# A change to a kernel

A Trainium2 kernel in raw Bass. Each change is traced through the code before it is run; then its result is given, and at the end why.

## The inputs

From the reference program:

~~~python
kernel_name = 'mk_seq_postln_d1_jaxref_r4_feef26'
_drawn_inputs = setup_inputs
def setup_inputs(seed: int=0):
    np.random.seed(seed)
    _w = jnp.asarray
    def _L0_attn_setup():
        import jax, jax.numpy as jnp
        import numpy as np
        B, N, C = (8, 1024, 256)
        key = jax.random.key(seed)
        k1, k2, k3 = jax.random.split(key, 3)
        x = jax.random.normal(k1, (B, N, C), dtype=jnp.float32)
        w_qkv = jax.random.normal(k2, (3 * C, C), dtype=jnp.float32) * C ** (-0.5)
        w_conv1 = jax.random.normal(k3, (C,), dtype=jnp.float32) * C ** (-0.5)
        return {'x': x, 'w_qkv': w_qkv, 'w_conv1': w_conv1}
    _L0_attn_in = _L0_attn_setup()
    def _L0_ffn_setup():
        import jax, jax.numpy as jnp
        import numpy as np
        D = 256
        H = 192
        E = 8
        K = 2
        NS = 2
        ROUTE_SCALE = 1.0
        def _gated_mlp(x, w1, w2):
            h = x @ w1.T
            y, g = jnp.split(h, 2, axis=-1)
            return y * jax.nn.silu(g) @ w2.T
        key = jax.random.key(seed)
        ks = jax.random.split(key, 6)
        s = 0.02
        return {'x': jax.random.normal(ks[0], (2, 256, D), jnp.float32), 'gate_w': jax.random.normal(ks[1], (E, D), jnp.float32) * s, 'W1': jax.random.normal(ks[2], (E, 2 * H, D), jnp.float32) * s, 'W2': jax.random.normal(ks[3], (E, D, H), jnp.float32) * s, 'Ws1': jax.random.normal(ks[4], (2 * NS * H, D), jnp.float32) * s, 'Ws2': jax.random.normal(ks[5], (D, NS * H), jnp.float32) * s}
    _L0_ffn_in = _L0_ffn_setup()
    _d = {'L0_attn_x': _L0_attn_in['x'], 'L0_attn_w_qkv': _L0_attn_in['w_qkv'], 'L0_attn_w_conv1': _L0_attn_in['w_conv1'], 'L0_ffn_gate_w': _L0_ffn_in['gate_w'], 'L0_ffn_W1': _L0_ffn_in['W1'], 'L0_ffn_W2': _L0_ffn_in['W2'], 'L0_ffn_Ws1': _L0_ffn_in['Ws1'], 'L0_ffn_Ws2': _L0_ffn_in['Ws2']}
    _x0 = _d['L0_attn_x']
    _d['L0_attn_x'] = jax.random.normal(jax.random.fold_in(jax.random.key(seed), 1), (2, 2048, 256), dtype=_x0.dtype)
    del _x0
    return _d
def setup_inputs(seed=0):
    import zlib
    import numpy as np
    out = dict(_drawn_inputs(seed))
    spreads = {}
    factors = {'L0_ffn_gate_w': 8.0,
     'L0_ffn_W1': 8.0,
     'L0_ffn_W2': 8.0,
     'L0_ffn_Ws1': 2.875,
     'L0_ffn_Ws2': 2.794}
    for name, (base, spread) in spreads.items():
        noise = np.random.default_rng([zlib.crc32(name.encode()), seed]).standard_normal(out[name].shape)
        drawn = base * np.exp(spread * noise) if base else spread * noise
        out[name] = jnp.asarray(drawn.astype(out[name].dtype))
    for name, factor in factors.items():
        out[name] = (out[name] * factor).astype(out[name].dtype)
    return out
~~~

## The kernel

This version passes the check below. Parts that the changes do not touch are left out, as marked.

~~~python
from contextlib import ExitStack
import numpy as np
import concourse.bass as bass
import concourse.mybir as mybir
F32 = mybir.dt.float32
F32R = mybir.dt.float32r
I32 = mybir.dt.int32
ALU = mybir.AluOpType
ACT = mybir.ActivationFunctionType
AX = mybir.AxisListType
RMAX = bass.bass_isa.ReduceOp.max
RADD = bass.bass_isa.ReduceOp.add
P = 128
B, N, C = 2, 2048, 256
TB = N // P
NT = B * TB
KC = C // P
E, K, H = 8, 2, 192
F = 2 * H
HS = 384
MC = HS // P
G = 4
GT = G * P
NG = NT // G
NP = NG // 2
EPS = 1e-5
SCALE = float(C) ** -0.5
CAP = B * N + P
BLOCKS = (K * B * N + E * (P - 1)) // P
NBK = -(-BLOCKS // 4) * 4
# ... lines 31 to 40 stand in the diff
        def sem(name):
            return ctx.enter_context(nc.semaphore(name))
        def pair(name):
            return [sem(f"{name}_even"), sem(f"{name}_odd")]
        xs = sb("xs", [P, NT, C])
        w1hi, w1lo = (sb(f"w1{n}", [P, E, KC, F], F32R) for n in ("hi", "lo"))
        w2hi, w2lo = (sb(f"w2{n}", [P, E, C], F32R) for n in ("hi", "lo"))
# ... lines 48 to 54 stand in the diff
        stage = sb("stage", [P, 2, 3072])
        bxhi, bxlo = ([sb(f"bx{n}{i}", [P, KC, P], F32R) for i in range(2)] for n in ("hi", "lo"))
        bhhi = [sb(f"bhhi{i}", [P, 2, P], F32R) for i in range(2)]
        bhlo = [sb(f"bhlo{i}", [P, P], F32R) for i in range(2)]
# ... lines 59 to 65 left out
        agent = sb("agent", [P, B, TB])
        tok = sb("tok", [P, B, TB])
        tok2 = sb("tok2", [P, B, TB])
        lv = sb("lv", [P, B, TB])
        att = sb("att", [P, C])
        small = sb("small", [P, B, 8])
        bst = sb("bst", [P, G, 6])
        mv = sb("mv", [P, NT, 2])
        rstd = sb("rstd", [P, NT])
        rn = sb("rn", [P, 3, TB])
        fmv = sb("fmv", [P, G, 2])
# ... lines 77 to 100 stand in the diff
        wq = mix[:, 0, :].rearrange("p (k c) -> p k c", k=KC)
        wv = mix[:, 1, :].rearrange("p (k c) -> p k c", k=KC)
# ... lines 103 to 117 stand in the diff
        agentf = agent[:].rearrange("p b t -> p (b t)")
        lvf = lv[:].rearrange("p b t -> p (b t)")
        bank_x, bank_y, bank_h, bank_t = banks[0:2], banks[2:4], banks[4:6], banks[6:8]
        s_x = [sem(f"x_loaded{n}") for n in range(2 * B)]
        s_wq, s_wkv, s_gate = sem("wq_loaded"), sem("wkv_loaded"), sem("gate_loaded")
        s_raw = [sem(f"raw_loaded{n}") for n in range(5)]
        s_whi, s_wlo, s_gset = sem("weights_hi"), sem("weights_lo"), sem("gate_split")
        s_mem, s_set = sem("cleared"), sem("constants")
        s_pad = sem("padding_written")
        s_dve, s_pe, s_act, s_pool = sem("att_vector"), sem("att_tensor"), sem("att_scalar"), sem("att_pool")
        s_ag, s_lv, s_add, s_stat, s_agg = sem("agent"), sem("token_logits"), sem("att_added"), sem("ln1_sums"), sem("ln1_stats")
        s_x2, s_xtp, s_xhi, s_xt = sem("x2"), sem("x2t_psum"), sem("x2t_hi"), sem("x2t")
        s_lg, s_sh, s_ex, s_m = sem("logits"), sem("logits_shifted"), sem("exps"), sem("chosen")
        s_pos, s_slot, s_sc = sem("positions"), sem("slots"), pair("scattered")
        (s_lsum, s_lmax, s_esum, s_rcp, s_score, s_top8, s_idx, s_sel, s_place, s_tmp) = (
            sem(f"route_{n}") for n in ("logits", "max", "sum", "reciprocal", "scores", "top8", "index", "masks",
                                        "places", "terms"))
        s_h = [sem(f"hidden_psum{m}") for m in range(MC)]
        s_sg = [sem(f"silu{m}") for m in range(MC)]
        s_pr = [sem(f"product{m}") for m in range(MC)]
        s_hhi = [sem(f"hidden_hi{m}") for m in range(MC)]
        s_ht = sem("hidden")
        s_z = [sem(f"shared_psum{u}") for u in range(2)]
        s_zev = [sem(f"shared_added{u}") for u in range(2)]
# ... lines 142 to 153 stand in the diff
        s_fin, s_out, s_tick = sem("ln2_ready"), pair("out_stored"), sem("wait_taken")
        block = ctx.enter_context(nc.Block())
        NEWTON = ("std_rcp", "square", "times_var", "newton", "rstd")
        DVE = ["tok_shift0", "tok_shift1", "g0", "max0", "tok_rcp0", "tok_rcp1", "tok0", "tok1", "sum_rcp0", "att0", "g1",
               "col0", "lmax0", "lneg0", "psum_rcp0", "max1", "sum_rcp1", "att1", "col1", "lmax1", "lneg1", "psum_rcp1",
               "s0", *(n + "0" for n in NEWTON), "s1", *(n + "1" for n in NEWTON)]
        PE = ["g0", "logits0", "g1", "col0", "r0", "logits1", "col1", "r1", "s0", "value0", "s1", "value1"]
        SCALAR = ["tok_exp0", "tok_exp1", "exp0", "p0", "exp1", "p1", "std0", "value1", "std1"]
# ... lines 162 to 170 left out
        def sl(start, size=1):
            return slice(start, start + size) if isinstance(start, int) else bass.ds(start, size)
        def groups(eng, body):
            for n in (1, 2):
                body(n, (n - 1) % 2)
            with eng.Fori(2, NP) as i:
                body(eng.snap(2 * i - 1), 0)
                body(eng.snap(2 * i), 1)
            for n in (NG - 1, NG):
                body(n, (n - 1) % 2)
        def later(n, by=1):
            return not isinstance(n, int) or n > by
        def more(n):
            return not isinstance(n, int) or n < NG
        def nth(n, of, k):
            return (n - 1) * of + k + 1
        def blocks(eng, step, each_four=None):
            def static(j):
                def at(d):
                    b = j + d
                    return (b // 2 + 1, b % 2, b // 4 + 1, b % 4) if 0 <= b < NBK else None
                return at
            for j in range(-AHEAD, 8):
                step(static(j))
            with eng.Fori(2, NBK // 4 - 1) as i:
# ... lines 196 to 198 left out
                def count(times, off):
# ... lines 200 to 208 left out
        def pad_regions(eng, experts):
            eng.wait_ge(s_mem, 2)
            eng.wait_ge(s_ends, 1)
            for e in experts:
                r = eng.value_load(zrow[0:1, e:e + 1], min_val=0, max_val=ROWS - P)
                eng.dma_start(rows_in[bass.ds(r, P), :], clear[:]).then_inc(s_pad, 16)
# ... lines 215 to 228 left out
        def _(sp):
            sp.dma_start(wq, w_qkv[0:C].rearrange("(k p) c -> p k c", p=P)).then_inc(s_wq, 16)
            sp.dma_start(wcol[:], w_conv).then_inc(s_wq, 16)
            for n in range(2 * B):
                half = slice(n % 2 * TB // 2, (n % 2 + 1) * TB // 2)
                sp.dma_start(xs[:, n * TB // 2:(n + 1) * TB // 2, :],
                             x[n // 2].rearrange("(p j) c -> p j c", j=TB)[:, half, :]).then_inc(s_x[n], 16)
            sp.dma_start(wkvt, w_kv_t.rearrange("(k p) c -> p k c", p=P)).then_inc(s_wkv, 16)
            sp.dma_start(wv, w_qkv[2 * C:3 * C].rearrange("(k p) c -> p k c", p=P)).then_inc(s_wkv, 16)
            sp.dma_start(gatef[:], gate_t.rearrange("(k p) e -> p k e", p=P)).then_inc(s_gate, 16)
            sp.dma_start(RAW[0][:, 0:S1].rearrange("p (k f) -> p k f", k=KC),
                         ws1_t.rearrange("(k p) f -> p k f", p=P)).then_inc(s_raw[0], 16)
            sp.dma_start(RAW[0][:, S1:].rearrange("p (m c) -> p m c", m=MC),
                         ws2_t.rearrange("(m p) c -> p m c", p=P)).then_inc(s_raw[0], 16)
            for n in range(2):
                if n == 1:
                    sp.wait_ge(s_whi, SPLIT[0])
                    sp.wait_ge(s_wlo, SPLIT[0])
                for e in range(4):
                    sp.dma_start(RAW[1 + n].rearrange("p (e k f) -> p e k f", e=4, k=KC)[:, e],
                                 w1_t[4 * n + e].rearrange("(k p) f -> p k f", p=P)).then_inc(s_raw[1 + n], 16)
            sp.wait_ge(s_whi, SPLIT[1])
            sp.wait_ge(s_wlo, SPLIT[1])
            sp.dma_start(RAW[3].rearrange("p (e c) -> p e c", e=E),
                         w2_t[:, 0:P].rearrange("e p c -> p e c")).then_inc(s_raw[3], 16)
            sp.wait_ge(s_whi, SPLIT[2])
            sp.wait_ge(s_wlo, SPLIT[2])
            for n in range(2):
                sp.dma_start(RAW[4][n * HR:(n + 1) * HR].rearrange("p (e c) -> p e c", e=E),
                             w2_t[:, P:H].rearrange("e p c -> p e c")).then_inc(s_raw[4], 16)
            sp.wait_ge(s_mem, 2)
            for n in range(IDLE):
                sp.dma_start(rows_in[E * CAP + n * P:E * CAP + (n + 1) * P, :], clear[:]).then_inc(s_pad, 16)
            pad_regions(sp, range(0, E // 2))
            for n in range(2):
                sp.wait_ge(s_sc[n], 16 * K * G * NP)
            sp.wait_ge(s_pad, 16 * (IDLE + E))
            sp.wait_ge(s_tbl, 1)
            sp.wait_ge(s_whi, SPLIT[4])
            sp.wait_ge(s_wlo, SPLIT[4])
# ... lines 269 to 292 stand in the diff
        def _(pool):
            pool.memset(ones[:], 1.0).then_inc(s_mem, 1)
            pool.memset(ident[:], 0.0)
# ... lines 296 to 302 stand in the diff
            pool.affine_select(out=tri[:], in_=tri[:], compare_op=ALU.is_gt, fill=0.0, base=0,
                               pattern=[[1, P]], channel_multiplier=-1)
# ... lines 305 to 310 stand in the diff
                for m, (dst, src) in enumerate(LO[n]):
                    pool.wait_ge(s_whi, SPLIT[n])
                    pool.tensor_tensor(dst, src, HI[n][m][0].bitcast(F32), ALU.subtract).then_inc(s_wlo, 1)
            for n in range(3):
                low(n)
            for b in range(B):
# ... lines 317 to 321 left out
            for q in range(NG):
                pool.wait_ge(s_slot, q + 1)
                for t in range(G):
                    for k in range(K):
# ... lines 326 to 342 stand in the diff
                act.wait_ge(s_raw[n], 16 * dmas)
                for dst, src in HI[n]:
                    act.activation(dst, src, ACT.Copy).then_inc(s_whi, 1)
            def channel_exp(b):
# ... lines 347 to 349 left out
                act.activation(att[:], banks[2][:, b * C:(b + 1) * C], ACT.Exp, bias=small[:, b, 0:1],
# ... lines 351 to 355 left out
            def std(b):
                act.wait_ge(s_agg, NP * (b + 1))
                act.activation(rn[:, 0, :], mv[:, b * TB:(b + 1) * TB, 1], ACT.Sqrt, bias=epst[:]).then_inc(s_act, 1)
            high(0, 2)
            for b in range(B):
# ... lines 361 to 371 left out
            def rows_hi(n):
                if later(n):
# ... lines 374 to 377 left out
            def group(n, par):
# ... lines 379 to 381 left out
                for m in range(MC):
                    buf = (par + m) % 2
                    act.wait_ge(s_h[m], n)
                    act.activation(sg[buf], banks[5 + 2 * buf][:], ACT.Silu).then_inc(s_sg[m], 1)
                    if m == 0 and later(n):
                        act.wait_ge(s_z[1], n - 1)
                    act.wait_ge(s_pr[m], n)
                    act.activation(hthi[:, m, :], prod[buf], ACT.Copy).then_inc(s_hhi[m], 1)
                if more(n):
                    rows_hi(n + 1)
                    if isinstance(n, int) and n == 2:
# ... lines 393 to 397 left out
            act.activation(att[:], banks[3][:, C:2 * C], ACT.Copy).then_inc(s_act, 1)
# ... lines 399 to 401 left out
            def step(at):
                if rows := at(1):
                    c, par, _, _ = rows
                    act.wait_ge(s_bxp[par], c)
                    act.activation(bxhi[par][:].rearrange("p k t -> p (k t)"), bank_x[par][:, 0:C],
                                   ACT.Copy).then_inc(s_bxhi[par], 1)
                if now := at(0):
                    c, par, _, _ = now
                    act.wait_ge(s_bh[par], c)
                    act.activation(bsg[par], bank_h[par][:, H:F], ACT.Silu).then_inc(s_bsg[par], 1)
                if hidden := at(-1):
                    c, par, _, _ = hidden
                    act.wait_ge(s_bhp[par], c)
                    act.activation(bhhi[par][:].rearrange("p k t -> p (k t)"), bank_t[par][:, 0:2 * P],
                                   ACT.Copy).then_inc(s_bhhi[par], 1)
                if result := at(-2):
# ... lines 418 to 424 stand in the diff
            with act.Fori(1, NG + 1) as n:
                act.wait_ge(s_var, n)
                act.activation(frn[:, 0, :], fmv[:, :, 1], ACT.Sqrt, bias=epst[:]).then_inc(s_std, 1)
        @block.tensor
        def _(pe):
            pe.wait_ge(s_wq, 32)
            pe.wait_ge(s_dve, 1)
            for k in range(KC):
                mm = pe.matmul(banks[0][:, 0:C], wide[:, 0, k * P:(k + 1) * P], wq[:, k, :],
                               start=(k == 0), stop=(k == KC - 1))
            mm.then_inc(s_pe, 1)
            def weighted_sum(bank, b, weight):
                for k in range(KC):
                    for t in range(TB):
                        mm = pe.matmul(bank[:, 8 * b + k:8 * b + k + 1], xs[:, b * TB + t, k * P:(k + 1) * P],
                                       weight[:, b, t:t + 1], start=(t == 0), stop=(t == TB - 1))
                return mm
            def with_matrix(row, spread, matrix):
                for k in range(KC):
                    mm = pe.matmul(row, spread[:, k * P:(k + 1) * P], matrix(k), start=(k == 0), stop=(k == KC - 1))
                return mm
            def channel_sums(b):
                pe.wait_ge(s_ag, TB * (b + 1))
                weighted_sum(banks[1], b, agent).then_inc(s_pe, 1)
            def channel_logits(b):
                pe.wait_ge(s_dve, dve(b, "g"))
                pe.wait_ge(s_wkv, 32)
                with_matrix(banks[2][:, b * C:(b + 1) * C], wide[:, 1 + b], lambda k: wkvt[:, k, 0:C]).then_inc(s_pe, 1)
            def column_and_r(b):
# ... lines 454 to 459 left out
                with_matrix(banks[4][:, b * C:(b + 1) * C], wide[:, 1 + b], lambda k: wv[:, k, :]).then_inc(s_pe, 1)
# ... lines 461 to 463 left out
            def value(b, row, spread):
                pe.wait_ge(s_dve, dve(b, "s"))
                with_matrix(row, spread, lambda k: wkvt[:, k, C:2 * C]).then_inc(s_pe, 1)
# ... lines 467 to 484 left out
            def places(n):
# ... lines 486 to 491 left out
                pe.matmul(banks[2][:, 64:64 + G * E].rearrange("p (t e) -> p t e", t=G), ones[:],
                          seen[:].unsqueeze(1).broadcast_to([P, G, E]), start=False, stop=True).then_inc(s_pos, 1)
            def group(n, par):
# ... lines 495 to 504 left out
                for m in range(MC):
                    buf = (par + m) % 2
                    if m == 2:
                        pe.wait_ge(s_pr[0], n)
                    elif later(n):
                        pe.wait_ge(s_pr[m + 1], n - 1)
                        if m == 0:
                            pe.wait_ge(s_zev[0], n - 1)
# ... lines 513 to 522 left out
                else:
                    pe.wait_ge(s_slot, NG)
                    pe.matmul(banks[2][:, 128:128 + E], ones[:], seen[:], start=True, stop=True).then_inc(s_cnt, 1)
                pe.wait_ge(s_pr[1], n)
                for u, bank in enumerate((banks[4 + 2 * (1 - par)], banks[3])):
                    if u == 1 and later(n):
                        pe.wait_ge(s_zev[1], n - 1)
# ... lines 530 to 542 left out
            pe.wait_ge(s_tbl, 1)
            pe.wait_ge(s_zev[1], NG)
# ... lines 545 to 555 left out
            def step(at):
                if rows := at(1):
                    c, par, quad, buf = rows
                    pe.wait_ge(s_ld[buf], 16 * quad)
# ... lines 560 to 562 left out
                if now := at(0):
                    c, par, _, buf = now
# ... lines 565 to 577 left out
                if result := at(-2):
                    c, par, _, buf = result
                    e = expert(c, par, (buf + 2) % 4)
                    pe.wait_ge(s_bht[par], c)
                    if not (isinstance(c, int) and c == 1):
                        pe.wait_ge(s_byev[par], c - 1)
# ... lines 584 to 588 left out
                    mm.then_inc(s_by[par], 1)
            blocks(pe, step, load_experts)
        @block.vector
        def _(vec):
            def spread(dst, col, scale):
                for k in range(KC):
                    ins = vec.tensor_scalar(dst[:, k * P:(k + 1) * P], ones[:], col[:, k:k + 1], scale, ALU.mult, ALU.mult)
                return ins
            vec.wait_ge(s_wq, 32)
            vec.wait_ge(s_mem, 1)
            spread(wide[:, 0, :], wcol, 1.0).then_inc(s_dve, 1)
            def dots(row, dst, b, done):
                for t in range(b * TB, (b + 1) * TB):
                    if t % (TB // 2) == 0:
                        vec.wait_ge(s_x[t // (TB // 2)], 16)
# ... lines 604 to 607 left out
            def tok_shift(b):
                vec.wait_ge(s_ag, TB * (b + 1))
                vec.tensor_tensor(tok2[:, b, :], agent[:, b, :], agent[:, b, :], ALU.subtract).then_inc(s_dve, 1)
            def spread_sums(b):
                vec.wait_ge(s_pe, pe_at(b, "g"))
                spread(wide[:, 1 + b, :], banks[1][:, 8 * b:8 * b + KC], SCALE).then_inc(s_dve, 1)
# ... lines 614 to 617 left out
            def channel_softmax(b):
# ... lines 619 to 621 left out
                vec.tensor_scalar(att[0:1, :], att[0:1, :], small[0:1, b, 7:8], None, ALU.mult).then_inc(s_dve, 1)
            def spread_column(b):
                vec.wait_ge(s_pe, pe_at(b, "col"))
                spread(wide[:, 1 + b, :], banks[3][:, 8 * b:8 * b + KC], 1.0).then_inc(s_dve, 1)
            def token_logits(b):
                vec.wait_ge(s_pe, pe_at(b, "r"))
                dots(banks[4][:, b * C:(b + 1) * C], lvf, b, s_lv)
                vec.wait_ge(s_lv, TB * (b + 1))
                vec.tensor_reduce(small[:, b, 2:3], lv[:, b, :], AX.X, ALU.max).then_inc(s_dve, 1)
                vec.wait_ge(s_pool, pool_at(b, "max"))
                vec.tensor_scalar(small[:, b, 4:5], small[:, b, 3:4], -1.0, None, ALU.mult).then_inc(s_dve, 1)
# ... lines 633 to 638 left out
            def add_attention(g, row):
                for t in range(g * G, (g + 1) * G):
                    ins = vec.scalar_tensor_tensor(xs[:, t, :], row, tokf[:, t:t + 1], xs[:, t, :], ALU.mult, ALU.add)
                ins.then_inc(s_add, 1)
                vec.wait_ge(s_add, g + 1)
                for t in range(G):
                    ins = vec.bn_stats(bst[:, t, :], xs[:, g * G + t, :])
                ins.then_inc(s_stat, 1)
                vec.wait_ge(s_stat, g + 1)
                for t in range(G):
                    ins = vec.bn_aggr(mv[:, g * G + t, :], bst[:, t, :])
                ins.then_inc(s_agg, 1)
            def inverse_std(b):
# ... lines 652 to 655 left out
                vec.tensor_tensor(rn[:, 2, :], rn[:, 1, :], rn[:, 1, :], ALU.mult).then_inc(s_dve, 1)
                vec.wait_ge(s_dve, dve(b, "square"))
                vec.scalar_tensor_tensor(rn[:, 2, :], var, EPS, rn[:, 2, :], ALU.add, ALU.mult).then_inc(s_dve, 1)
                vec.wait_ge(s_dve, dve(b, "times_var"))
                vec.tensor_scalar(rn[:, 2, :], rn[:, 2, :], -0.5, 1.5, ALU.mult, ALU.add).then_inc(s_dve, 1)
                vec.wait_ge(s_dve, dve(b, "newton"))
                vec.tensor_tensor(rstd[:, b * TB:(b + 1) * TB], rn[:, 1, :], rn[:, 2, :], ALU.mult).then_inc(s_dve, 1)
                vec.wait_ge(s_dve, dve(b, "rstd"))
            vec.wait_ge(s_pe, 1)
            for b in range(B):
                dots(banks[0][:, 0:C], agentf, b, s_ag)
# ... lines 667 to 670 left out
            vec.tensor_tensor(gate[:, :, 1, :], gatef[:], gate[:, :, 0, :].bitcast(F32), ALU.subtract).then_inc(s_gset, 1)
            spread_sums(0)
            channel_max(0)
            for b in range(B):
                vec.wait_ge(s_act, act_at(b, "tok_exp"))
                vec.reciprocal(tok2[:, b, :], tok[:, b, :]).then_inc(s_dve, 1)
            for b in range(B):
                vec.wait_ge(s_dve, dve(b, "tok_rcp"))
                vec.tensor_tensor(tok[:, b, :], tok[:, b, :], tok2[:, b, :], ALU.mult).then_inc(s_dve, 1)
# ... lines 680 to 687 left out
            spread_value(0, wide[:, 1])
            vec.wait_ge(s_pe, pe_at(0, "value"))
            for g in range(NP):
                add_attention(g, banks[6][:, 0:C])
            inverse_std(0)
            vec.wait_ge(s_set, 1)
            def normalise(n, par):
                tile = (n - 1) * G if isinstance(n, int) else vec.snap((n - 1) * G)
# ... lines 696 to 702 stand in the diff
                for k in range(KC):
# ... lines 704 to 710 stand in the diff
                vec.wait_ge(s_lsum, n)
                vec.tensor_reduce(r4[:, 0], rt[:, 0], AX.X, ALU.max).then_inc(s_lmax, 1)
                vec.wait_ge(s_lmax, n)
                vec.tensor_tensor(rt[:, 1], rt[:, 0], r4[:, 0].unsqueeze(2).broadcast_to([P, G, E]),
                                  ALU.subtract).then_inc(s_sh, 1)
                vec.wait_ge(s_ex, n)
                vec.tensor_reduce(r4[:, 1], rt[:, 2], AX.X, ALU.add).then_inc(s_esum, 1)
                vec.wait_ge(s_esum, n)
                vec.reciprocal(r4[:, 2], r4[:, 1]).then_inc(s_rcp, 1)
                vec.wait_ge(s_rcp, n)
                vec.tensor_tensor(rt[:, 3], rt[:, 2], r4[:, 2].unsqueeze(2).broadcast_to([P, G, E]),
                                  ALU.mult).then_inc(s_score, 1)
                vec.wait_ge(s_score, n)
                vec.sem_inc(s_tick, 1)
                for t in range(G):
                    ins = vec.max(m8[:, t, :], rt[:, 3, t, :])
                ins.then_inc(s_top8, 1)
                vec.wait_ge(s_top8, n)
                vec.sem_inc(s_tick, 1)
                for t in range(G):
                    ins = vec.max_index(i8[:, t, :], m8[:, t, :], rt[:, 3, t, :])
                ins.then_inc(s_idx, 1)
                vec.tensor_copy(top[:, sl(tile, G), :], m8[:, :, 0:K])
                vec.wait_ge(s_idx, n)
                for k in range(K):
# ... lines 736 to 742 stand in the diff
                vec.wait_ge(s_pos, n)
                vec.tensor_tensor(rt[:, 8], banks[2][:, 64:64 + G * E].rearrange("p (t e) -> p t e", t=G),
                                  ebase[:].unsqueeze(1).broadcast_to([P, G, E]), ALU.add).then_inc(s_place, 1)
                vec.tensor_reduce(rt[:, 4, 0, :], rt[:, 7].rearrange("p t e -> p e t"), AX.X, ALU.add)
                vec.wait_ge(s_place, n)
                for k in range(K):
                    ins = vec.tensor_tensor(rt[:, 5 + k], rt[:, 5 + k], rt[:, 8], ALU.mult)
                ins.then_inc(s_tmp, 1)
                vec.wait_ge(s_tmp, n)
                vec.tensor_tensor(seen[:], seen[:], rt[:, 4, 0, :], ALU.add)
                for k in range(K):
                    with nc.allow_low_precision(reason="row numbers below 2**24: exact"):
                        ins = vec.tensor_reduce(slot[:, sl(tile, G), k:k + 1], rt[:, 5 + k], AX.X, ALU.add)
                ins.then_inc(s_slot, 1)
            steps = [0]
            def table(ins):
# ... lines 759 to 772 stand in the diff
                vec.memset(unit, 1.0)
                table(vec.tensor_copy(count, banks[2][:, 128:128 + E]))
                vec.tensor_tensor(zrow[:], count[0:1, :], ebase[0:1, :], ALU.add).then_inc(s_ends, 1)
                table(vec.tensor_tensor(over, thr[:].unsqueeze(1).broadcast_to([P, E, NT]),
# ... lines 777 to 794 stand in the diff
                    table(vec.scalar_tensor_tensor(pack[:], pack[:], float(E), near[k], ALU.mult, ALU.add))
# ... lines 796 to 802 stand in the diff
                        slots(n, tile)
                    vec.wait_ge(s_sg[m], n)
                    vec.tensor_tensor(prod[buf], banks[4 + 2 * buf][:], sg[buf], ALU.mult).then_inc(s_pr[m], 1)
                    vec.wait_ge(s_hhi[m], n)
                    vec.tensor_tensor(htlo[:, m, :], prod[buf], hthi[:, m, :].bitcast(F32), ALU.subtract).then_inc(s_ht, 1)
                    if m == 0 and more(n):
                        if isinstance(n, int) and n == 1:
# ... lines 810 to 814 left out
                    block_table()
                for u, bank in enumerate((banks[4 + 2 * (1 - par)], banks[3])):
                    if isinstance(n, int) and n <= 2:
                        vec.wait_ge(s_act, act_at(1, "value"))
# ... lines 819 to 838 stand in the diff
                    vec.wait_ge(s_bxhi[par], c)
                    vec.tensor_tensor(bxlo[par][:].rearrange("p k t -> p (k t)"), bank_x[par][:, 0:C],
                                      bxhi[par][:].rearrange("p k t -> p (k t)").bitcast(F32),
                                      ALU.subtract).then_inc(s_bx[par], 1)
                if now := at(0):
                    c, par, _, _ = now
                    vec.wait_ge(s_bsg[par], c)
                    vec.tensor_tensor(bprod[par][:, 0:H], bank_h[par][:, 0:H], bsg[par], ALU.mult)
                    vec.tensor_tensor(bprod[par][:, H:2 * P], bank_h[par][:, P:H], bsg[par][:, P:H],
                                      ALU.mult).then_inc(s_bpr[par], 1)
                if hidden := at(-1):
                    c, par, _, _ = hidden
                    vec.wait_ge(s_bhhi[par], c)
                    vec.tensor_tensor(bhlo[par][:], bank_t[par][:, 0:P], bhhi[par][:, 0, :].bitcast(F32), ALU.subtract)
                    vec.tensor_tensor(bhhi[par][HR:P, 1, :], bank_t[par][HR:P, P:2 * P],
                                      bhhi[par][HR:P, 1, :].bitcast(F32), ALU.subtract).then_inc(s_bht[par], 1)
# ... lines 855 to 869 stand in the diff
                for t in range(G):
                    ins = vec.bn_stats(bst[:, t, :], z[:, t, :])
                ins.then_inc(s_bst, 1)
                vec.wait_ge(s_bst, n)
                vec.sem_inc(s_tick, 1)
                for t in range(G):
                    ins = vec.bn_aggr(fmv[:, t, :], bst[:, t, :])
                ins.then_inc(s_var, 1)
# ... lines 878 to 880 left out
                vec.tensor_tensor(frn[:, 2, :], frn[:, 1, :], frn[:, 1, :], ALU.mult).then_inc(s_n[1], 1)
                vec.wait_ge(s_n[1], n)
                vec.scalar_tensor_tensor(frn[:, 2, :], fmv[:, :, 1], EPS, frn[:, 2, :], ALU.add, ALU.mult).then_inc(s_n[2], 1)
                vec.wait_ge(s_n[2], n)
                vec.tensor_scalar(frn[:, 2, :], frn[:, 2, :], -0.5, 1.5, ALU.mult, ALU.add).then_inc(s_n[3], 1)
                vec.wait_ge(s_n[3], n)
                vec.tensor_tensor(frn[:, 3, :], frn[:, 1, :], frn[:, 2, :], ALU.mult).then_inc(s_n[4], 1)
                vec.wait_ge(s_n[4], n)
                for t in range(G):
                    ins = vec.tensor_scalar(z[:, t, :], z[:, t, :], fmv[:, t, 0:1], frn[:, 3, t:t + 1], ALU.subtract,
                                            ALU.mult)
                ins.then_inc(s_fin, 1)
            groups(vec, final)
def kernel(**inputs):
# ... lines 895 to 899 left out
    arrays = {
        "x": laid("L0_attn_x"),
        "w_qkv": laid("L0_attn_w_qkv"),
        "w_kv_t": np.ascontiguousarray(np.transpose(inputs["L0_attn_w_qkv"])[:, C:]),
# ... lines 904 to 910 left out
    args = [nc.dram_tensor(n, a.shape, mybir.dt.from_np(a.dtype), kind="ExternalInput").ap() for n, a in arrays.items()]
# ... lines 912 to 915 left out
~~~

## The check

Each version is built for the chip and then run in the instruction-level simulator with its race detector on. The run must end, and the outputs must be finite and agree with the reference within bounds. A version can fail by a data race, a semaphore race, a deadlock, NaN or inf, wrong values, a read of memory that it has not written, or a refusal by the build. The simulator fills memory that was never written with NaN and refuses most reads of bytes that still belong to an earlier tile.

## Change 1, to the kernel above

~~~diff
--- before.py
+++ after.py
@@ -31,10 +31,12 @@
 AHEAD = 3
 IDLE = 8
 ROWS = E * CAP + IDLE * P
+CX = C + 2
+DUMMY = K * B * N
 HR = H - P
 def post_norm_layer(nc, x, w_qkv, w_kv_t, w_conv, gate_t, w1_t, w2_t, ws1_t, ws2_t, out):
-    rows_in = nc.dram_tensor("rows_in", [ROWS, C], F32, kind="Internal").ap()
-    rows_out = nc.dram_tensor("rows_out", [NBK * P, C], F32, kind="Internal").ap()
+    rows_in = nc.dram_tensor("rows_in", [ROWS, CX], F32, kind="Internal").ap()
+    rows_out = nc.dram_tensor("rows_out", [DUMMY + K * P, C], F32, kind="Internal").ap()
     with ExitStack() as ctx:
         def sb(name, shape, dt=F32):
             return ctx.enter_context(nc.sbuf_tensor(name, shape, dt))
@@ -48,7 +50,7 @@
         w2rhi, w2rlo = (sb(f"w2r{n}", [P, E, C], F32R) for n in ("hi", "lo"))
         ws1hi, ws1lo = (sb(f"ws1{n}", [P, KC, 2 * HS], F32R) for n in ("hi", "lo"))
         ws2hi, ws2lo = (sb(f"ws2{n}", [P, MC, C], F32R) for n in ("hi", "lo"))
-        x2 = [sb(f"x2_{n}", [P, G, C]) for n in range(2)]
+        x2 = [sb(f"x2_{n}", [P, G, CX]) for n in range(2)]
         xthi, xtlo = (sb(f"xt{n}", [P, KC, GT], F32R) for n in ("hi", "lo"))
         hthi, htlo = (sb(f"ht{n}", [P, MC, GT], F32R) for n in ("hi", "lo"))
         mix = sb("mix", [P, 4, GT])
@@ -77,24 +79,24 @@
         frn = sb("frn", [P, 4, G])
         top = sb("top", [P, NT, K])
         slot = sb("slot", [P, NT, K], I32)
-        eid = sb("eid", [P, NT, K])
-        place = sb("place", [P, NT, K], I32)
+        twice = sb("twice", [P, NT])
+        place = sb("place", [P, NBK], I32)
         rt = sb("rt", [P, 9, G, E])
         r4 = sb("r4", [P, 3, G])
         seen = sb("seen", [P, E])
         ebase = sb("ebase", [P, E])
-        jota = sb("jota", [1, NBK])
+        jota = sb("jota", [P, NBK])
         thr = sb("thr", [P, NT])
-        te = sb("te", [1, 2, NBK])
+        te = sb("te", [P, 2, NBK])
         tc = sb("tc", [P, 6, E])
-        clear = sb("clear", [P, C])
+        clear = sb("clear", [P, CX])
         m8 = sb("m8", [P, G, 8])
         i8 = sb("i8", [P, G, 8], mybir.dt.uint32)
         eota = sb("eota", [P, E])
         zrow = sb("zrow", [1, E], I32)
         brow = sb("brow", [1, NBK], I32)
         bexp = sb("bexp", [1, NBK], I32)
-        bexpf = sb("bexpf", [1, NBK])
+        bexpf = sb("bexpf", [P, NBK])
         pack = sb("pack", [1, NBK // 4 - 1])
         packed = sb("packed", [1, NBK // 4 - 1], I32)
         banks = [ctx.enter_context(nc.psum_tensor(f"bank{n}", [P, 512], F32)) for n in range(8)]
@@ -103,15 +105,15 @@
         wkvt = mix[:, 2:4, :]
         sg = [mix[:, n, :] for n in range(2)]
         prod = [mix[:, 2 + n, :] for n in range(2)]
-        wide = x2[0]
-        junk = x2[1]
+        wide = x2[0][:, :, 0:C]
+        junk = x2[1][:, :, 0:C]
         flat = stage[:, 0, :]
-        xg = [flat[:, n * C:(n + 1) * C] for n in range(4)]
-        bsg = [flat[:, 1024 + n * H:1024 + (n + 1) * H] for n in range(2)]
-        bprod = [flat[:, 1408 + n * 2 * P:1408 + (n + 1) * 2 * P] for n in range(2)]
-        by = [flat[:, 1920 + n * C:1920 + (n + 1) * C] for n in range(4)]
-        got = [[stage[:, k, n * G * C:(n + 1) * G * C].rearrange("p (t c) -> p t c", t=G) for n in range(2)]
-               for k in range(K)]
+        xg = [flat[:, n * CX:(n + 1) * CX] for n in range(4)]
+        bsg = [flat[:, 1040 + n * H:1040 + (n + 1) * H] for n in range(2)]
+        bprod = [flat[:, 1424 + n * 2 * P:1424 + (n + 1) * 2 * P] for n in range(2)]
+        by = [flat[:, 1936 + n * C:1936 + (n + 1) * C] for n in range(4)]
+        got = [stage[:, n, 0:G * K * C].rearrange("p (t k c) -> p t k c", t=G, k=K) for n in range(2)]
+        summed = [mix[:, 2 * n:2 * n + 2, :].rearrange("p a (t c) -> p (a t) c", c=C) for n in range(2)]
         mvf = mv[:].rearrange("p t s -> p (t s)")
         topf = top[:].rearrange("p t k -> p (t k)")
         tokf = tok[:].rearrange("p b t -> p (b t)")
@@ -142,12 +144,13 @@
         s_cnt, s_tb, s_tbl, s_pack = (sem("counts"), sem("table_steps"), sem("block_table"),
                                        sem("experts_packed"))
         s_ends = sem("ends_of_regions")
-        s_place_out = sem("result_places")
+        s_to = sem("block_places")
         s_ld = [sem(f"rows_loaded{n}") for n in range(4)]
         s_bxp, s_bxhi, s_bx = pair("rows_t_psum"), pair("rows_t_hi"), pair("rows_t")
         s_bh, s_bsg, s_bpr = pair("expert_hidden"), pair("expert_silu"), pair("expert_product")
         s_bhp, s_bhhi, s_bht = pair("expert_ht_psum"), pair("expert_ht_hi"), pair("expert_ht")
-        s_by, s_byev, s_st = pair("expert_out"), pair("expert_row"), pair("rows_stored")
+        s_by, s_byev = pair("expert_out"), pair("expert_row")
+        s_st = [sem(f"rows_stored{n}") for n in range(4)]
         s_got, s_first, s_sum = pair("gathered"), sem("first_added"), sem("summed")
         s_bst, s_var, s_std = sem("ln2_sums"), sem("ln2_stats"), sem("ln2_std")
         s_n = [sem(f"ln2_newton{n}") for n in range(5)]
@@ -269,24 +272,30 @@
             def step(at):
                 if load := at(AHEAD):
                     c, par, quad, buf = load
+                    taken = quad * 4 + (buf - 7)
+                    if not isinstance(taken, int):
+                        taken = sp.snap(taken)
                     if not (isinstance(c, int) and c <= 2):
                         sp.wait_ge(s_bxp[par], c - 2)
+                    if not (isinstance(quad, int) and quad == 1):
+                        sp.wait_ge(s_to, taken)
                     r = sp.value_load(brow[0:1, block_id(c, par)], min_val=0, max_val=ROWS - P)
                     sp.dma_start(xg[buf], rows_in[bass.ds(r, P), :]).then_inc(s_ld[buf], 16)
-                store = at(-2)
-                if store and store[1] == 1:
-                    c, par, quad, buf = store
-                    for n in range(2):
-                        sp.wait_ge(s_byev[n], c)
-                    sp.dma_start(rows_out[sl((c - 1) * 2 * P, 2 * P), :].rearrange("(n p) c -> p n c", n=2),
-                                 flat[:, 1920 + (buf - 1) * C:1920 + (buf + 1) * C].rearrange("p (n c) -> p n c", n=2)
-                                 ).then_inc(s_st[buf // 2], 16)
             blocks(sp, step)
-            for q in range(NG):
-                sp.wait_ge(s_fin, q + 1)
-                n = q * G
-                sp.dma_start(out[n // TB].rearrange("(p j) c -> p j c", j=TB)[:, n % TB:n % TB + G, :],
-                             got[0][q % 2]).then_inc(s_out[q % 2], 16)
+            for n in range(4):
+                sp.wait_ge(s_st[n], 16 * (NBK // 4))
+            tokens = rows_out[0:DUMMY].rearrange("(b p j k) c -> b p j k c", b=B, p=P, k=K)
+            for q in range(NG + 2):
+                if q < NG:
+                    if q >= 2:
+                        sp.wait_ge(s_sum, q - 1)
+                    n = q * G
+                    sp.dma_start(got[q % 2], tokens[n // TB][:, n % TB:n % TB + G]).then_inc(s_got[q % 2], 16)
+                if q >= 2:
+                    sp.wait_ge(s_fin, q - 1)
+                    n = (q - 2) * G
+                    sp.dma_start(out[n // TB].rearrange("(p j) c -> p j c", j=TB)[:, n % TB:n % TB + G, :],
+                                 summed[q % 2]).then_inc(s_out[q % 2], 16)
             for par in range(2):
                 sp.wait_ge(s_out[par], 16 * NP)
         @block.gpsimd
@@ -296,7 +305,9 @@
             pool.memset(epst[:], EPS)
             pool.memset(seen[:], 0.0)
             pool.memset(tri[:], 1.0)
-            pool.memset(clear[:], 0.0).then_inc(s_mem, 1)
+            pool.memset(clear[:, 0:C], 0.0)
+            pool.iota(clear[:, C:CX], [[0, 2]], base=DUMMY, channel_multiplier=K,
+                      allow_small_or_imprecise_dtypes=True).then_inc(s_mem, 1)
             pool.wait_ge(s_mem, 2)
             pool.affine_select(out=ident[:], in_=ident[:], compare_op=ALU.not_equal, fill=1.0, base=0,
                                pattern=[[-1, P]], channel_multiplier=1)
@@ -305,6 +316,8 @@
             pool.iota(ebase[:], [[CAP, E]], base=0, channel_multiplier=0, allow_small_or_imprecise_dtypes=True)
             pool.iota(eota[:], [[1, E]], base=0, channel_multiplier=0, allow_small_or_imprecise_dtypes=True)
             pool.iota(jota[:], [[1, NBK]], base=0, channel_multiplier=0, allow_small_or_imprecise_dtypes=True)
+            pool.iota(twice[:], [[K * N, B], [K, TB]], base=0, channel_multiplier=K * TB,
+                      allow_small_or_imprecise_dtypes=True)
             pool.iota(thr[:], [[P, NT]], base=0, channel_multiplier=0,
                       allow_small_or_imprecise_dtypes=True).then_inc(s_set, 1)
             def low(n):
@@ -326,17 +339,16 @@
                         pool.indirect_dma_start(
                             rows_in[0:E * CAP, :], bass.IndirectOffsetOnAxis(slot[:, q * G + t, k:k + 1], 0),
                             x2[q % 2][:, t, :], None).then_inc(s_sc[q % 2], 16)
-            for n in range(2):
-                pool.wait_ge(s_st[n], 16 * (NBK // 4))
-            pool.wait_ge(s_place_out, 1)
-            for q in range(NG):
-                if q >= 2:
-                    pool.wait_ge(s_out[q % 2], 16 * (q // 2))
-                for t in range(G):
-                    for k in range(K):
-                        pool.indirect_dma_start(
-                            got[k][q % 2][:, t, :], None, rows_out[:, :],
-                            bass.IndirectOffsetOnAxis(place[:, q * G + t, k:k + 1], 0)).then_inc(s_got[q % 2], 16)
+            pool.wait_ge(s_tbl, 1)
+            for j in range(NBK):
+                buf = j % 4
+                pool.wait_ge(s_ld[buf], 16 * (j // 4 + 1))
+                pool.tensor_scalar(place[:, j:j + 1], xg[buf][:, C + 1:CX], bexpf[:, j:j + 1], xg[buf][:, C:C + 1],
+                                   ALU.is_equal, ALU.add).then_inc(s_to, 1)
+                pool.wait_ge(s_to, j + 1)
+                pool.wait_ge(s_byev[j % 2], j // 2 + 1)
+                pool.indirect_dma_start(rows_out[:, :], bass.IndirectOffsetOnAxis(place[:, j:j + 1], 0), by[buf],
+                                        None).then_inc(s_st[buf], 16)
         @block.scalar
         def _(act):
             def high(n, dmas):
@@ -418,7 +430,7 @@
                     c, par, quad, buf = result
                     act.wait_ge(s_by[par], c)
                     if not (isinstance(quad, int) and quad == 1):
-                        act.wait_ge(s_st[buf // 2], 16 * (quad - 1))
+                        act.wait_ge(s_st[buf], 16 * (quad - 1))
                     act.activation(by[buf], bank_y[par][:, 0:C], ACT.Copy).then_inc(s_byev[par], 1)
             blocks(act, step)
             act.preload_act_table(ACT.Sqrt)
@@ -696,7 +708,7 @@
                 if later(n, 2):
                     vec.wait_ge(s_sc[par], (n - 1 - par) * (16 * K * G // 2))
                 for t in range(G):
-                    ins = vec.tensor_scalar(x2[par][:, t:t + 1, :], xs[:, sl(tile + t), :], mvf[:, sl(2 * (tile + t))],
+                    ins = vec.tensor_scalar(x2[par][:, t:t + 1, 0:C], xs[:, sl(tile + t), :], mvf[:, sl(2 * (tile + t))],
                                             rstd[:, sl(tile + t)], ALU.subtract, ALU.mult)
                 ins.then_inc(s_x2, 1)
             def rows_lo(n):
@@ -704,7 +716,7 @@
                     vec.wait_ge(s_xhi, nth(n, KC, k))
                     ins = vec.tensor_tensor(xtlo[:, k, :], banks[k][:], xthi[:, k, :].bitcast(F32), ALU.subtract)
                 ins.then_inc(s_xt, 1)
-            def route(n, tile):
+            def route(n, tile, par):
                 vec.wait_ge(s_lg, n)
                 vec.tensor_reduce(rt[:, 0], banks[2][:, 0:2 * G * E].rearrange("p (t h e) -> p t e h", t=G, h=2), AX.X,
                                   ALU.add).then_inc(s_lsum, 1)
@@ -736,7 +748,8 @@
                     ins = vec.tensor_tensor(rt[:, 5 + k], eota[:].unsqueeze(1).broadcast_to([P, G, E]),
                                             i8[:, :, k:k + 1].broadcast_to([P, G, E]), ALU.is_equal)
                 ins.then_inc(s_sel, 1)
-                vec.tensor_copy(eid[:, sl(tile, G), :], i8[:, :, 0:K])
+                vec.tensor_copy(x2[par][:, :, C + 1:CX], i8[:, :, 1:2])
+                vec.tensor_copy(x2[par][:, :, C:C + 1], twice[:, sl(tile, G)].unsqueeze(2))
                 vec.wait_ge(s_sel, n)
                 vec.tensor_tensor(rt[:, 7], rt[:, 5], rt[:, 6], ALU.add).then_inc(s_m, 1)
             def slots(n, tile):
@@ -759,14 +772,11 @@
                 steps[0] += 1
                 ins.then_inc(s_tb, 1)
                 vec.wait_ge(s_tb, steps[0])
-            count, nblk, last, unit, shift = (tc[:, n, :] for n in range(5))
+            count, nblk, last, unit = (tc[:, n, :] for n in range(4))
             bid, start = te[:, 0, :], te[:, 1, :]
             space = stage[:, 1, :]
-            grid = [space[0:1, n * NBK * E:(n + 1) * NBK * E].rearrange("p (j e) -> p j e", e=E) for n in range(2)]
+            grid = [space[:, n * NBK * E:(n + 1) * NBK * E].rearrange("p (j e) -> p j e", e=E) for n in range(2)]
             over = space[:, 2 * NBK * E:2 * NBK * E + E * NT].rearrange("p (e t) -> p e t", e=E)
-            own = [space[:, 1408 + n * NT * K * E:1408 + (n + 1) * NT * K * E].rearrange("p (s e) -> p s e", e=E)
-                   for n in range(2)]
-            flat_k = [a[:].rearrange("p t k -> p (t k)") for a in (eid, slot, place)]
             def block_table():
                 vec.wait_ge(s_cnt, 1)
                 vec.wait_ge(s_wlo, SPLIT[4])
@@ -777,18 +787,18 @@
                                         count.unsqueeze(2).broadcast_to([P, E, NT]), ALU.is_lt))
                 table(vec.tensor_reduce(nblk, over, AX.X, ALU.add))
                 table(vec.tensor_tensor_scan(last, unit, nblk, 0.0, ALU.mult, ALU.add))
-                table(vec.tensor_tensor(grid[0], jota[:].unsqueeze(2).broadcast_to([1, NBK, E]),
-                                        last[0:1, :].unsqueeze(1).broadcast_to([1, NBK, E]), ALU.is_ge))
-                table(vec.tensor_tensor(grid[1], grid[0], nblk[0:1, :].unsqueeze(1).broadcast_to([1, NBK, E]), ALU.mult))
+                table(vec.tensor_tensor(grid[0], jota[:].unsqueeze(2).broadcast_to([P, NBK, E]),
+                                        last.unsqueeze(1).broadcast_to([P, NBK, E]), ALU.is_ge))
+                table(vec.tensor_tensor(grid[1], grid[0], nblk.unsqueeze(1).broadcast_to([P, NBK, E]), ALU.mult))
                 vec.tensor_reduce(bid, grid[0], AX.X, ALU.add)
                 table(vec.tensor_reduce(start, grid[1], AX.X, ALU.add))
                 vec.tensor_scalar(bexpf[:], bid, float(E - 1), None, ALU.min)
-                vec.tensor_scalar(bexp[:], bid, float(E - 1), None, ALU.min)
+                vec.tensor_scalar(bexp[:], bid[0:1], float(E - 1), None, ALU.min)
                 table(vec.tensor_tensor(start, jota[:], start, ALU.subtract))
                 table(vec.tensor_scalar(bid, bid, float(CAP), None, ALU.mult))
-                table(vec.scalar_tensor_tensor(brow[:], start, float(P), bid, ALU.mult, ALU.add))
+                table(vec.scalar_tensor_tensor(brow[:], start[0:1], float(P), bid[0:1], ALU.mult, ALU.add))
                 vec.engine_nop().then_inc(s_tbl, 1)
-                near = [bexpf[:, o:o + NBK - 4].rearrange("o (q f) -> o q f", f=4)[:, :, f]
+                near = [bexpf[0:1, o:o + NBK - 4].rearrange("o (q f) -> o q f", f=4)[:, :, f]
                         for o, f in ((0, 2), (0, 3), (4, 0), (4, 1), (4, 2), (4, 3))]
                 table(vec.tensor_copy(pack[:], near[5]))
                 for k in (4, 3, 2, 1):
@@ -796,7 +806,7 @@
                 vec.scalar_tensor_tensor(packed[:], pack[:], float(E), near[0], ALU.mult, ALU.add).then_inc(s_pack, 1)
             def group(n, par):
                 tile = (n - 1) * G if isinstance(n, int) else vec.snap((n - 1) * G)
-                route(n, tile)
+                route(n, tile, par)
                 for m in range(MC):
                     buf = (par + m) % 2
                     if m == 2:
@@ -819,20 +829,13 @@
                         add_attention(NP + 2 * (n - 1) + u, att[:])
                     vec.wait_ge(s_z[u], n)
                     vec.tensor_tensor(xs[:, sl(tile + 2 * u, 2), :], bank[:].rearrange("p (t c) -> p t c", t=2),
-                                      x2[par][:, 2 * u:2 * u + 2, :], ALU.add).then_inc(s_zev[u], 1)
+                                      x2[par][:, 2 * u:2 * u + 2, 0:C], ALU.add).then_inc(s_zev[u], 1)
                 if isinstance(n, int) and n == 2:
                     inverse_std(1)
             normalise(1, 0)
             spread_value(1, junk[:, G - 1])
             rows_lo(1)
             groups(vec, group)
-            table(vec.tensor_tensor(shift, last, nblk, ALU.subtract))
-            table(vec.scalar_tensor_tensor(shift, shift, float(P), ebase[:], ALU.mult, ALU.subtract))
-            table(vec.tensor_tensor(own[0], eota[:].unsqueeze(1).broadcast_to([P, NT * K, E]),
-                                    flat_k[0].unsqueeze(2).broadcast_to([P, NT * K, E]), ALU.is_equal))
-            table(vec.tensor_tensor(own[1], own[0], shift.unsqueeze(1).broadcast_to([P, NT * K, E]), ALU.mult))
-            table(vec.tensor_reduce(flat_k[0], own[1], AX.X, ALU.add))
-            vec.tensor_tensor(flat_k[2], flat_k[1], flat_k[0], ALU.add).then_inc(s_place_out, 1)
             def step(at):
                 if rows := at(1):
                     c, par, _, _ = rows
@@ -855,15 +858,17 @@
             blocks(vec, step)
             def final(n, par):
                 tile = (n - 1) * G if isinstance(n, int) else vec.snap((n - 1) * G)
-                vec.wait_ge(s_got[par], (n + 1 - par) * (16 * K * G // 2))
-                z = got[0][par]
-                for t in range(G):
-                    ins = vec.scalar_tensor_tensor(z[:, t:t + 1, :], z[:, t:t + 1, :], topf[:, sl((tile + t) * K)],
+                if later(n, 2):
+                    vec.wait_ge(s_out[par], (n - 1 - par) * (16 // 2))
+                vec.wait_ge(s_got[par], (n + 1 - par) * (16 // 2))
+                z = summed[par]
+                for t in range(G):
+                    ins = vec.scalar_tensor_tensor(z[:, t:t + 1, :], got[par][:, t:t + 1, 0, :], topf[:, sl((tile + t) * K)],
                                                    xs[:, sl(tile + t), :], ALU.mult, ALU.add)
                 ins.then_inc(s_first, 1)
                 vec.wait_ge(s_first, n)
                 for t in range(G):
-                    ins = vec.scalar_tensor_tensor(z[:, t:t + 1, :], got[1][par][:, t:t + 1, :],
+                    ins = vec.scalar_tensor_tensor(z[:, t:t + 1, :], got[par][:, t:t + 1, 1, :],
                                                    topf[:, sl((tile + t) * K + 1)], z[:, t:t + 1, :], ALU.mult, ALU.add)
                 ins.then_inc(s_sum, 1)
                 vec.wait_ge(s_sum, n)
~~~

### Trace

1. Hunks in order.
- Constants: `CX` = 258, `DUMMY` = 8192; `rows_in` is [ROWS, 258], `rows_out` is [8448, 256].
- `x2` becomes [P, 4, 258].
- `eid` goes; `twice` and `place` [P, NBK] arrive; `jota`, `te`, `bexpf` take 128 partitions; `clear` is [P, 258].
- `wide` and `junk` are sliced to 0:C; `xg`, `bsg`, `bprod`, `by`, `got` are re-laid in `stage`; `summed` aliases `mix`.
- Semaphores: `s_to` is new, `s_st` has four members.
- Sync: loads wait on `s_to`; block stores go; direct loads into `got`, stores from `summed`.
- Pool: iota into `clear[:, C:CX]` and `twice`; gathers become a `place` computation and a scatter of `by[buf]`.
- Scalar: waits on `s_st[buf]`.
- Vector: `route` writes columns 256 and 257 of `x2[par]`; the table covers P partitions; the `shift` block goes; `final` writes `summed`.

2. Layout. BLOCKS = (8192 + 1016) // 128 = 71, so NBK = 72. In `flat`: `xg` 0..1032, `bsg` 1040..1424, `bprod` 1424..1936, `by` 1936..2960, below 3072 and disjoint. `got[n]` takes 2048 floats of `stage[:, n]`. `grid` takes 0..1152 and `over` 1152..1408 of `space`. SBUF growth per partition is 64 + 8 + 128 + 288 − 512 bytes, below zero; the widened [1, ·] tiles already reserved their bytes on all partitions.

3. Addressing. `twice[p, b*16+j]` = 4096b + 2j + 32p, which equals row ((b·128 + p)·16 + j)·2 of the `"(b p j k)"` view. Column 257 holds the second expert. `place` = (col257 == bexpf) + col256 gives k = 1 in the second expert's block and k = 0 otherwise. Padding rows carry 8192 + 2p in both columns; the comparison is false, so they land at 8192..8446, inside 8448. Indices are unique within one scatter, and every row below 8192 is written once.

4. The load wait `taken = quad * 4 + (buf - 7)`. Block b has quad = b//4 + 1, so taken = b − 3. Block 4 waits for `s_to` ≥ 1 (block 0's `place` done), block 40 for 37, block 71 for 68. Each time it is the pool read of the previous user of `xg[buf]`. The hazard on `xg` closes there.

5. Deadlock in the block phase? Load b needs pool iteration b−4's `tensor_scalar`, which follows the wait on `s_byev` for block b−5. Scalar evacuates block b−5 at its step b−3, after `at(1)` for block b−2, which needs only load b−2. Scalar's wait `s_st[buf] ≥ 16*(quad-1)` needs scatter b−4, issued after evacuation b−4. All chains point to lower blocks. The final waits `16 * (NBK // 4)` = 288 match 18 scatters per buffer. Each `s_st[buf]` has one DMA in flight, since the next scatter on it follows Scalar's wait.

6. Pool's read of `bexpf`. `pool.wait_ge(s_tbl, 1)` is met by `vec.engine_nop().then_inc(s_tbl, 1)`, which comes after three `table` waits that follow the `bexpf` write. Ordered. `place` is waited on by `pool.wait_ge(s_to, j + 1)` before the scatter. An int32 output from a float `tensor_scalar` also occurs at `bexp`, on Vector; whether the builder accepts it with two pointer scalars on GpSimd, the Trainium skill does not say. Both scalars are fp32 in SBUF.

7. Columns 256 and 257 of `x2[par]`. Written in `route(n)` before `s_m`; the scatter waits `s_slot` ≥ q+1, incremented later by Vector in `slots`. The previous scatter from that buffer was awaited in `normalise` through `s_sc[par]`. The read of `i8[:, :, 1:2]` follows `vec.wait_ge(s_idx, n)`; `twice` is covered by `vec.wait_ge(s_set, 1)`. No gap.

8. `clear`. `s_mem` still reaches 2. The memset of 0:C carries no increment now; the iota behind it on the same queue does, on the same partitions and cores, and the columns are disjoint. Readers wait `s_mem` ≥ 2.

9. Final phase counts. `s_got[par]` wait: n=1 gives 2·8 = 16, n=2 gives 16, n=3 gives 32, n=8 gives 64; one DMA per group. Sync waits `s_sum` ≥ q−1 before overwriting `got[q%2]`, the group q−2 read. `s_out` wait: n=3 gives 16, n=4 gives 16, n=8 gives 48. For q=2 Sync loads, then waits `s_fin` ≥ 1 and stores `summed[0]`; `q % 2` equals (q−2) % 2. No cycle. `got` overwrites `xg`, `bsg`, `by` only after all scatters complete, which follow the last evacuations. Pool's last `xg` read precedes its last scatter by the `s_to` wait. `summed` over `mix` is written after `s_got`, long after `sg` and `prod` retire.

10. Dummy rows of `rows_out`. Question: do two scatters write the same DRAM rows unordered? Every block with padding writes rows 8192 + 2p for its padded partitions. An expert's last block has padding from partition count mod 128 up to 127, so partition 127 writes row 8446 in nearly every tail block. Real blocks number at most 71, so idle blocks exist at the end; `brow` for them is `start*P + E*CAP`, the `clear` rows, and all 128 partitions go to 8192 + 2p.

11. Ordering between scatters j and j+1. Before scatter j+1 the pool waits on `s_ld`, `s_to` and `s_byev[(j+1)%2]`. The evacuation of block j+1 waited only for `s_st[(j+1)%4]`, the scatter of block j−3. Nothing waits for scatter j, on `s_st[j%4]`. The Trainium skill's "DMA: Bandwidth & Descriptors" states that two DMAs through the same engine or queue are not ordered and only the completion semaphore orders them. With counts near 1024 per expert, each needs about 8 or 9 blocks, near 68 in sum. Then block 67 is a tail with padding and 68..71 are idle: scatters 68, 69, 70, 71 all write rows 8192..8446 with no wait between them. Even at 71 real blocks, tail block 70 and idle block 71 share row 8446. This is an unordered write-after-write in DRAM on every input.

12. The removed gather block took the waits on `s_st`, `s_place_out` and `s_out`; the first moved to Sync, the last to `final`. The earlier stores wrote disjoint row ranges, so the overlap of step 11 is new.

13. Weighing. Values are right, because the dummy rows are never read, and no deadlock or unwritten read appears. The certain fault is the overlap of the last scatters on rows 8192..8446, met at the end of the block phase. A build refusal of the GpSimd `tensor_scalar` would come earlier but has no support in the printed lines. The forecast is a data race, with a pass as the alternative should those writes go unflagged.

Verdict before the run: it fails with a data race (chance of passing: 36 in 100).

### Result

The version failed with a data race.

~~~text
RaceCondition: Single-core race (core 0)
WRITE(rows_out) without proper synchronization with prior op WRITE(rows_out) that updates rows_stored3 to 272, but this WRITE only waited on rows_stored3 >= 256. Both are SDMA packets (numbered per (queue, engine) ring, over the whole run, in the order their producers registered them): prior is packet #131 on SWDGE queue 0 (qPoolDynamic) engine 4; current is packet #132 on SWDGE queue 0 (qPoolDynamic) engine 0: different SDMA engines of one queue, and nothing but a waited semaphore orders packets across engines. Remedy: wait the earlier DMA's semaphore before issuing the later one, or keep eve [cut]
Prior Instruction I-1209 :  PL DMACopy out=[dt.float32@rows_out_set:[[256, 8448], [1, 256]]] in=[dt.float32@stage_set+2704:[[6144, 128], [1, 256]], dt.int32@place_set+67:[[72, 128], [1, 1]], R[Pool_last_index_1207]] queue=qPoolDynamic mode=Copy oob_is_err=True cce_op=AluOpType.bypass single_packet=False ant_dge_precooked=False  update:S[rows_stored3]+=16
Current Instruction I-1216 :  PL DMACopy out=[dt.float32@rows_out_set:[[256, 8448], [1, 256]]] in=[dt.float32@stage_set+1936:[[6144, 128], [1, 256]], dt.int32@place_set+68:[[72, 128], [1, 1]], R[Pool_last_index_1214]] queue=qPoolDynamic mode=Copy oob_is_err=True cce_op=AluOpType.bypass single_packet=False ant_dge_precooked=False  update:S[rows_stored0]+=16
~~~

## Trying a fix

Steps 10 and 11 found this overlap on the padding rows of rows_out. I-1209 is scatter 67 (place+67, raising rows_stored3 to 16 * 17 = 272); I-1216 is scatter 68, knowing only rows_stored3 >= 256, scatter 63. Pool must wait for scatter j - 1 before issuing scatter j.

~~~diff
--- before.py
+++ after.py
@@ -348,4 +348,6 @@
                 pool.wait_ge(s_to, j + 1)
                 pool.wait_ge(s_byev[j % 2], j // 2 + 1)
+                if j >= 1:
+                    pool.wait_ge(s_st[(j - 1) % 4], 16 * ((j - 1) // 4 + 1))
                 pool.indirect_dma_start(rows_out[:, :], bass.IndirectOffsetOnAxis(place[:, j:j + 1], 0), by[buf],
                                         None).then_inc(s_st[buf], 16)
~~~

Before scatter 68 Pool waits s_st[3] >= 16 * (67 // 4 + 1) = 272, the whole of scatter 67; the same holds for every j, so all writes to rows 8192..8446 form one chain. The wait depends only on a DMA already issued, so it adds no cycle, and the next increment of each s_st member follows it. Totals stay 288 per member. The remaining risk is a fault in the final phase, which the run had not reached. Chance of passing: 87 in 100.

The patched version passed the check.

The patched version passed, which bears out the overlap named in steps 10 and 11, though it was not run on a chip. The wait cures it but adds more order than needed: neighbouring scatters of full blocks, whose rows are disjoint, no longer overlap. The cause's "Pool must wait" is too strong. Separate spare rows for each block, in place of the shared `base=DUMMY, channel_multiplier=K`, could also remove the conflict.

## Why change 1 failed

The deciding rule comes from the Trainium skill, "DMA: Bandwidth & Descriptors": only a waited completion semaphore orders a DMA's write after an earlier DMA's write, and a shared queue does not. Before the change, each store from Sync had its own row range of `rows_out`, so its stores needed no order among themselves.

By the code only the checker objects: `tokens = rows_out[0:DUMMY]` never reads the contested rows (not run on a chip). The patch does order the writes, but by the code the outputs are the same with and without it.

The trace in hindsight. Steps 10 and 11 decided it: padding rows shared by all blocks, and no wait on `s_st[j%4]` before scatter j+1. Both name the wrong row for tail blocks. `pad_regions` writes `clear` from `zrow` = `count` + `ebase`, so padded partition q of a tail block holds row q − (count mod 128) of `clear`, and its destinations run upward from 8192. The row that a padded tail shares with an idle block in every case is 8192, not 8446 as step 10 (partition 127) and step 11 (blocks 70 and 71) say. The overlap itself stands.

The total of about 68 real blocks in step 11 was an estimate. The reported pair fits it, though the message does not name the rows. The runs settle both doubts of steps 6 and 13: the GpSimd `tensor_scalar` with two pointer scalars builds, and overlapping writes to unread rows are flagged. Step 5 rested on left-out TensorE waits ("needs only load b−2"). The failing run stopped before the final phase; the patched version ran to the end and so carried out the counts of step 9.

To carry over. When direct stores become indirect scatters, work out where the padding rows land. A spare row that two scatters both write is an unordered write-after-write unless something, such as a wait, direct or through another engine, for the earlier one's completion semaphore, shows the earlier one complete before the later one is issued. Scatters that can be in flight together without such a wait need spare rows of their own.
